# A change to a kernel

A Trainium2 kernel in raw Bass. Each change is traced through the code before it is run; then its result is given, and at the end why.

## The inputs

From the reference program:

~~~python
kernel_name = 'mk_conv_attn_hybrid_d2_conv_nhwc256_r2_b9772a'
~~~

The reference program's inputs, by name, type and shape:

~~~text
x: float32 [8, 32, 32, 128]
L0_conv_dw1: float32 [128]
L0_conv_pw1: float32 [128, 128]
L0_conv_b1: float32 [128]
L0_conv_dw2: float32 [128]
L0_conv_pw2: float32 [128, 128]
L0_conv_b2: float32 [128]
L0_conv_gamma: float32 [1]
L1_attn_W_in: float32 [584, 128]
L1_attn_conv_w: float32 [320, 4]
L1_attn_conv_b: float32 [320]
L1_attn_dt_bias: float32 [8]
L1_attn_A_log: float32 [8]
L1_attn_Dp: float32 [8]
L1_attn_gnorm_w: float32 [256]
L1_attn_norm_w: float32 [128]
L1_attn_W_out: float32 [128, 256]
L1_ffn_router_w: float32 [8, 128]
L1_ffn_w1: float32 [8, 341, 128]
L1_ffn_w2: float32 [8, 128, 341]
L1_ffn_w3: float32 [8, 341, 128]
~~~

## The kernel

This version passes the check below. Parts that the changes do not touch are left out, as marked.

~~~python
import concourse.bass as bass
from concourse import mybir
from contextlib import ExitStack
def conv_attn_ssm_moe(nc, x, xT, dw1, pw1, b1, dw2, pw2, b2, gamma, w_zdt, w_xbc, conv_w, conv_b,
                      dt_bias, a_log, d_skip, gnorm_w, norm_w, w_outT, routerT, w1T, w3T, w2T, out):
    fp32, bf16, f32r = mybir.dt.float32, mybir.dt.bfloat16, mybir.dt.float32r
    ALU, ACT, AX = mybir.AluOpType, mybir.ActivationFunctionType, mybir.AxisListType
    P = 128
    TILES = x.shape[0] // P
    NT = 8
    SEQ = NT * P
    C = x.shape[1]
    H, HD, NS = 8, 32, 32
    DI = H * HD
    TAPS = 4
    LAG = 6
    ATANH = [1.0, 0.33333157962211934, 0.20012429465084794, 0.1398064909942622, 0.14087686162896493]
    E, TOP = 8, 2
    HID = w1T.shape[2]
    HC = [(P * k, min(P, HID - P * k)) for k in range(-(-HID // P))]
    TOKENS = TILES * P
    SPLIT = 6
    PARTS = (SPLIT * NT, TILES - SPLIT * NT)
    REGION = [tiles * P + P for tiles in PARTS]
    FIRST_ROW = [0, E * REGION[0] + E * P]
    COUNT = [TOP * tiles + E for tiles in PARTS]
    FIRST_SLOT = [0, COUNT[0]]
    SLOTS = sum(COUNT)
    ROWS = FIRST_ROW[1] + E * REGION[1] + E * P
    ROW = C + 2
    GROUP = 4
    DIGITS = GROUP + 2
    PAD = TOP * TOKENS
    LN_EPS, RMS_EPS, FLT_EPS = 1e-5, 1e-5, 1.1920928955078125e-07
    ctx = ExitStack()
    with ctx:
        def sb(name, shape, dt=fp32):
            return ctx.enter_context(nc.sbuf_tensor(name, shape, dt))
        def ps(name, shape, dt=fp32):
            return ctx.enter_context(nc.psum_tensor(name, shape, dt))
        def sem(name):
            return ctx.enter_context(nc.semaphore(name))
# ... lines 43 to 47 left out
        HP = P // 2
        pickm = sb("pickm", [P, 16, HP], bf16)
        pick = sb("pick", [P, 16, P], bf16)
        mhalf = sb("mhalf", [P, 2])
# ... lines 52 to 60 left out
        XT, X = sb("XT", [P, SEQ]), sb("X", [P, NT, C])
        QH, QL = sb("QH", [P, 2, SEQ], f32r), sb("QL", [P, 2, SEQ], f32r)
        V = sb("V", [P, NT, C])
        PR, PT = sb("PR", [P, SEQ]), sb("PT", [P, SEQ])
        NM, RS, RG = sb("NM", [P, NT]), sb("RS", [P, NT]), sb("RG", [P, NT])
        TA = sb("TA", [P, NT, C])
        BN = sb("BN", [P, NT, 6])
        MV = sb("MV", [P, NT, 2])
        st = sb("st", [P, 2, 7, 4])
        XN = sb("XN", [P, 2, C])
        TR = sb("TR", [P, NT, C])
        XNT = sb("XNT", [P, 2 * P])
        XBC = sb("XBC", [P, 3, TAPS - 1 + SEQ])
        CV, TH = sb("CV", [P, 3, 2 * P]), sb("TH", [P, 3, 2 * P])
        SX = sb("SX", [P, 2, 3, 2 * P])
        CTP = sb("CTP", [P, 2, 2 * P])
        TZ = sb("TZ", [P, 2, DI])
        SZ = sb("SZ", [P, 3, 2, DI])
        dts = sb("dts", [P, 10, 2, H])
        DT = sb("DT", [P, 2, 2, H])
        CT = sb("CT", [P, 2, 2, H])
        ECUM, ETOT, DEC = (sb(n, [P, 2, 2, H]) for n in ("ECUM", "ETOT", "DEC"))
# ... lines 83 to 86 left out
        XDT = sb("XDT", [P, 2, DI + HD])
        XW, YO, Y2 = (sb(n, [P, DI]) for n in ("XW", "YO", "Y2"))
        YG = sb("YG", [P, DI])
        BNAT, GT = sb("BNAT", [P, P]), sb("GT", [P, P])
        ED, M = sb("ED", [P, H, P]), sb("M", [P, H, P])
        ST, STE = sb("ST", [P, DI]), sb("STE", [P, DI])
        SQ, SS = sb("SQ", [P, DI]), sb("SS", [P, 1])
        RY = sb("RY", [P, 2, 2])
        YT = sb("YT", [P, 2, P])
# ... lines 96 to 98 left out
        NMN = sb("NMN", [P, 2, NT])
        XA = sb("XA", [P, TOP, NT, ROW])
        rT = sb("rT", [P, E])
        XR, LR = (sb(n, [P, NT, E]) for n in ("XR", "LR"))
        RB = sb("RB", [P, E])
        LG, PB, SA = (sb(n, [P, NT, E]) for n in ("LG", "PB", "SA"))
        OHS = sb("OHS", [P, NT, E], bf16)
        PM = sb("PM", [P, TOP, NT, E])
        OH = sb("OH", [P, TOP, NT, E])
        M8 = sb("M8", [P, NT, 8])
        IX = sb("IX", [P, NT, 8], mybir.dt.uint32)
        IXF = sb("IXF", [P, NT, TOP])
        r8 = sb("r8", [P, 6, NT])
        OFF, OFFE = sb("OFF", [P, E]), sb("OFFE", [P, E])
        iota8, ebase = sb("iota8", [P, E]), sb("ebase", [P, 2, E])
        TOK = sb("TOK", [P, NT])
        SLF = sb("SLF", [P, TOP, NT])
        SL = sb("SL", [P, TOP, NT], mybir.dt.uint32)
        ZT = XA[:].rearrange("p a t c -> p (a t) c")
        ZI = sb("ZI", [P, 2, E], mybir.dt.uint32)
        pidx = sb("pidx", [P, 1])
        NTE, CTE = sb("NTE", [P, E]), sb("CTE", [P, E])
        NTI = sb("NTI", [P, E], mybir.dt.int32)
        itile = sb("itile", [P, SLOTS])
        GE = [a[:, 0:n * E].rearrange("p (t e) -> p t e", e=E) for a, n in zip((TA[:].rearrange("p t c -> p (t c)"), SX[:].rearrange("p a m t -> p (a m t)")), COUNT)]
        TB = sb("TB", [P, 3, SLOTS])
        EXPERT = sb("EXPERT", [P, SLOTS + DIGITS])
        DIGS = sb("DIGS", [P, SLOTS + 1])
        TBI = sb("TBI", [P, 2, SLOTS + 1], mybir.dt.int32)
        W1, W3 = sb("W1", [P, E * HID]), sb("W3", [P, E * HID])
        W2 = sb("W2", [P, E, len(HC), C])
        GX = sb("GX", [P, GROUP, ROW])
        GXT = TA[:, 0:2, :]
        HP3 = P * len(HC)
        SH = XT[:, 0:2 * HP3].rearrange("p (a h) -> p a h", a=2)
        WS = XBC[:].rearrange("p m t -> p (m t)")[:, 0:4 * HID].rearrange("p (a w h) -> p a w h", a=2, w=2)
        HT = V[:].rearrange("p t c -> p (t c)")[:, 0:2 * len(HC) * P].rearrange("p (a k t) -> p a k t", a=2, t=P)
        YE = sb("YE", [P, GROUP, C])
        DIX = sb("DIX", [P, GROUP, 1], mybir.dt.uint32)
        GATE = sb("GATE", [P, GROUP, 1])
        xg = nc.dram_tensor("rows_by_expert", [ROWS, ROW], fp32, kind="Internal").ap()
        zt = nc.dram_tensor("padding_rows", [E * P, ROW], fp32, kind="Internal").ap()
        yg = nc.dram_tensor("results_by_choice", [PAD + 2 * E * P, C], fp32, kind="Internal").ap()
        pX, pY = ps("pX", [P, 2 * 512]), ps("pY", [P, 2 * 512])
        pa, pb, pc, pd = (ps(n, [P, 512]) for n in ("pa", "pb", "pc", "pd"))
        S = {}
        wide = lambda a, k: a[:, k * SEQ:(k + 1) * SEQ]
        rows_ = XA[:].rearrange("p a t c -> p (a t c)")
        heads = lambda a: a[:].rearrange("p h t -> p (h t)")
        Y01 = [[PR[:], PT[:]], [heads(ED), heads(M)], [TR[:].rearrange("p t c -> p (t c)"), X[:].rearrange("p t c -> p (t c)")],
               [rows_[:, 0:SEQ], rows_[:, SEQ:2 * SEQ]]]
        Y01 = [[a.rearrange("p (t c) -> p t c", c=C) for a in two] for two in Y01]
        def s(name):
            if name not in S:
                S[name] = sem(name)
            return S[name]
        def upto(eng, name, base, c):
            if not isinstance(base, int):
                eng.wait_ge(s(name), base + c)
            elif base + c > 0:
                eng.wait_ge(s(name), min(base + c, TILES))
        def rows_written(c_, b):
            n = b // NT + 1
            return (s(f"scattered{c_}"), 16 * NT * n) if n <= SPLIT else (s(f"late{c_}"), 16 * NT * (n - SPLIT))
        def apart(eng):
            eng.sem_inc(s("apart"), 1)
        class Steps:
            def __init__(self, eng, name, base, c, tiles, per_tile):
                self.eng, self.sem, self.n = eng, s(name), 0
                self.start, self.total = base * per_tile + c * per_tile, tiles * per_tile
            def did(self, ins, last=False):
                self.n += 1
                assert self.n < self.total
                if last:
                    ins.then_inc(self.sem, self.total - self.n + 1)
                    self.n = self.total
                else:
                    ins.then_inc(self.sem, 1)
            def settle(self):
                self.eng.wait_ge(self.sem, self.start + self.n)
            def then(self, ins, last=False):
                self.did(ins, last)
                self.settle()
        def there(base, c):
            return not isinstance(base, int) or 0 <= base + c < TILES
        def experts_of(eng, t):
            packed = eng.value_load(TBI[0:1, 1, bass.ds(t, 1)], min_val=0, max_val=E ** DIGITS - 1)
            return [packed // E ** j % E for j in range(DIGITS)]
        block = ctx.enter_context(nc.Block())
        def batches(eng, step):
            for i in range(TILES + NT):
                step(i // NT * NT, i % NT)
        PIECES = {1: 0, 2: 1, 3: 2, 4: 3}
        LATE_ROWS = {g: (2 * (g - 5), 2 * (g - 5) + 1) for g in range(5, 5 + NT)}
        TABLE = {25: 0, 27: 1, 29: 2, 31: 3, 33: 4, 35: 5}
        LEAD, TURN = 13, FIRST_SLOT[1] // GROUP - 1
        GROUPS = SLOTS // GROUP
        ADDS = {TURN + 5 + b: b for b in range(SPLIT)}
        HALF = NT * C // 2
        def slot_groups(eng, group, between):
            for g in range(LEAD):
                group(g * GROUP)
                between(g)
            with eng.Fori(LEAD * GROUP, (TURN - 1) * GROUP + 1, GROUP) as t:
                group(t)
            for g in range(TURN, GROUPS):
                group(g * GROUP)
                between(g)
        NLOAD = 1 + 4 + 2 + 3 + 3 + 2 + 1 + 1
        @block.sync
        def _(sp):
            def load(dst, src):
                sp.dma_start(dst, src).then_inc(s("loaded"), 16)
# ... lines 212 to 235 left out
            def load_expert(dst, src):
                sp.dma_start(dst, src).then_inc(s("experts_loaded"), 16)
# ... lines 238 to 246 left out
            def load_xT(n):
                sp.wait_ge(s("v_ps"), n * NT)
                sp.dma_start(XT[:], xT[n * P:n * P + P, :]).then_inc(s("xT_loaded"), 16)
# ... lines 250 to 255 left out
            def fill_up(p_, experts):
                sp.wait_ge(s("zi_ready"), p_ + 1)
                for x_ in experts:
                    first = FIRST_ROW[p_] + x_ * REGION[p_]
                    row = sp.value_load(ZI[0:1, p_, x_:x_ + 1], min_val=first, max_val=first + REGION[p_] - P)
                    sp.dma_start(xg[bass.ds(row, P), :], zt[x_ * P:x_ * P + P, :]).then_inc(s("filled_up"), 16)
            def rows_complete(p_):
                sp.wait_ge(s("table_ready"), p_ + 1)
                for c_ in range(TOP):
                    sp.wait_ge(*rows_written(c_, (SPLIT - 1) * NT if p_ == 0 else TILES - NT))
                sp.wait_ge(s("filled_up"), 16 * E * (p_ + 1))
            def fetch(t, j):
                row = sp.value_load(TBI[0:1, 0, bass.ds(t + j, 1)], min_val=0, max_val=ROWS - P)
                if not (isinstance(t, int) and t == 0):
                    sp.wait_ge(s("gxt_ps"), t + j + 1 - GROUP)
                    sp.wait_ge(s("dix_ready"), t + j + 1 - GROUP)
                sp.dma_start(GX[:, j, :], xg[bass.ds(row, P), :]).then_inc(s(f"gx{j}_loaded"), 16)
            def fetches(t):
                for j in range(GROUP):
                    fetch(t, j)
            def results_written(slots):
                for j in range(GROUP):
                    sp.wait_ge(s(f"ye{j}_scattered"), 16 // GROUP * slots)
            def y_load(b, h):
                for c_ in range(TOP):
                    first = b * NT * P + h * NT // 2 * P + c_ * TOKENS
                    src = yg[first:first + NT // 2 * P, :].rearrange("(t p) c -> p t c", p=P)
                    sp.dma_start(Y01[b % len(Y01)][c_][:, h * NT // 2:(h + 1) * NT // 2, :], src).then_inc(s(f"y{b % len(Y01)}{h}_loaded"), 16)
# ... lines 284 to 314 left out
        def _(pe):
            mm = nc.tensor.matmul
            def project_q(halves):
                for h in halves:
                    mm(pX[:, 512 * h:512 * h + 512], pw1s[:], XT[:, 512 * h:512 * h + 512], start=True, stop=True).then_inc(s("q_ps"), NT // 2)
            def project_v():
                for j in range(NT):
                    last = mm(pX[:, P * j:P * j + P], XT[:, P * j:P * j + P], pw2s[:], start=True, stop=True)
                last.then_inc(s("v_ps"), NT)
            def step(base, i):
                o, k, e, d = i - 1, i - LAG, i - LAG - 1, i - 5
                fa, fb = i - 3, i - 4
# ... lines 327 to 330 left out
                if there(base, o):
# ... lines 332 to 335 left out
                    for j in range(NT):
                        last = nc.tensor.transpose(pY[:, P * j:P * j + P], PR[:, P * j:P * j + P], ident[:])
                    last.then_inc(s("pT_ps"), 1)
                if there(base, i):
                    upto(pe, "q_ready", base, NT)
# ... lines 341 to 360 left out
                if there(base, e):
# ... lines 362 to 370 left out
                    for m in range(2):
                        last = mm(y_heads[:, 4 * m:4 * m + 4, 0:HD], SX[:, (e // 2) % 2, m, P * (e % 2):P * (e % 2) + P], diagD[:, m, :], start=False, stop=True, skip_group_check=True)
                    last.then_inc(s("ydiag_ps"), 1)
                if there(base, k):
                    upto(pe, "bc_ready", base, k + 1)
                    upto(pe, "t_ready", base, o)
                    for m in range(3):
                        last = nc.tensor.transpose(pa[:, P * m:P * m + P], SX[:, par, m, tk], ident[:])
                    mm(pa[:, 3 * P:4 * P], SX[:, par, 2, tk], CTP[:, par, tk], start=True, stop=True, skip_group_check=True).then_inc(s("xs_ready"), 1)
                if there(base, k):
                    upto(pe, "ct3_ready", base, k + 1)
# ... lines 382 to 490 left out
            pe.wait_ge(s("consts"), 1)
            batches(pe, step)
            pe.wait_ge(s("experts_loaded"), 16 * 5)
            pe.wait_ge(s("table_ready"), 1)
            def x_T(t, j):
                j, t = j % GROUP, t + j // GROUP * GROUP
                pe.wait_ge(s(f"gx{j}_loaded"), t * 4 + 16)
                nc.tensor.transpose(pa[:, 0:P], GX[:, j, 0:C], ident[:]).then_inc(s("gxt_ps"), 1)
            def hidden(n, par, between):
                pe.wait_ge(s("gxt_ready"), n)
                pe.wait_ge(s("w1_ready"), n)
                for k, (h0, hn) in enumerate(HC):
                    last = mm(pX[0:hn, 512 * par + P * k:512 * par + P * k + P], WS[:, par, 0, h0:h0 + hn], GXT[:, par, :], start=True, stop=True, skip_group_check=True)
                last.then_inc(s("h1_ps"), 1)
                between()
                pe.wait_ge(s("w3_ready"), n)
                for k, (h0, hn) in enumerate(HC):
                    last = mm(pY[0:hn, 512 * par + P * k:512 * par + P * k + P], WS[:, par, 1, h0:h0 + hn], GXT[:, par, :], start=True, stop=True, skip_group_check=True)
                last.then_inc(s("h3_ps"), 1)
            def result(n, par, expert):
                pe.wait_ge(s("hh_ready"), n)
                if not isinstance(n, int) or n > 2:
                    pe.wait_ge(s("ye_ready"), n - 2)
                else:
                    pe.wait_ge(s("st_ready"), TILES)
                    pe.wait_ge(s("yo_ready"), TILES)
                    pe.wait_ge(s("t2_ready"), TILES)
                for k, (h0, hn) in enumerate(HC):
                    last = mm((pd, pb)[par][:, 0:C], HT[0:hn, par, k, :], W2[0:hn, bass.ds(expert, 1), k, :], start=k == 0, stop=k == len(HC) - 1)
                last.then_inc(s("y_ps"), 1)
            def group(t):
                experts = experts_of(pe, t)
                for j in range(GROUP):
                    def between():
                        if not (isinstance(t, int) and t + j == SLOTS - 1):
                            x_T(t, j + 1)
                    hidden(t + j + 1, j % 2, between)
                    if not (isinstance(t, int) and t + j == 0):
                        result(t + j, (j - 1) % 2, experts[j])
            def between(g):
                if g in PIECES:
                    step(TILES + NT, PIECES[g])
                if g == TURN - 1:
                    pe.wait_ge(s("table_ready"), 2)
            for name in ("gT_ready", "t_ready", "bnat_ready", "expD_ready", "nm_ready", "xdt_ready"):
                pe.wait_ge(s(name), TILES)
            x_T(0, 0)
            slot_groups(pe, group, between)
            result(SLOTS, 1, experts_of(pe, SLOTS)[0])
        @block.scalar
        def _(act):
            A = nc.scalar.activation
            for dst, src in ((pcol[:, 4:5], gamma.rearrange("(a n) -> a n", a=1).broadcast_to([P, 1])), (pcol[:, 0:1], dw1.rearrange("(p a) -> p a", a=1)), (pw1s[:], pw1), (pcol[:, 2:3], b1.rearrange("(p a) -> p a", a=1)),
                             (pcol[:, 1:2], dw2.rearrange("(p a) -> p a", a=1)), (pw2s[:], pw2)):
                act.dma_start(dst, src).then_inc(s("q_loaded"), 16)
            def take_q(base, halves):
                for h in halves:
                    q = slice(512 * h, 512 * h + 512)
                    act.wait_ge(s("q_ps"), base + NT // 2 + NT // 2 * h)
                    A(QH[:, base // NT % 2, q], pX[:, q], ACT.Identity, bias=pcol[:, 2:3]).then_inc(s("qh_ready"), NT // 2)
            def step(base, i):
                o, k, e, d = i - 1, i - LAG, i - LAG - 1, i - 5
                fa, fb = i - 3, i - 4
# ... lines 554 to 556 left out
                if there(base, o):
                    upto(act, "pT_ps", base, o + 1)
                    upto(act, "o_ps", base, o)
                    A(PT[:], pY[:], ACT.Copy).then_inc(s("pt_act"), 1)
# ... lines 561 to 564 left out
                if front_b:
                    for j in range(2):
                        upto(act, "z_ps", base, fb + j + 1)
                        upto(act, "sz_ready", base, fb)
                        A(TZ[:, j, :], (pb, pd)[j][:, 0:DI], ACT.Tanh).then_inc(s("tz_ready"), 1)
                if i == 7 and there(base, -NT):
                    upto(act, "rstd2_first", base, 0)
# ... lines 572 to 578 left out
                if front_a and base == 0:
                    upto(act, "norm_ready", base, fa + 2)
                    upto(act, "xnT_ps", base, fa)
                    for j in range(2):
                        last = A(XN[:, j, :], TA[:, fa % NT + j, :], ACT.Identity, bias=st[:, (fa // 2) % 2, 5, 2 + j:3 + j], scale=st[:, (fa // 2) % 2, 4, 2 + j:3 + j])
                    last.then_inc(s("xn_ready"), 2)
                if there(base, i):
                    upto(act, "nm_ready", base, i + 1)
                    upto(act, "pT_ps", base, i)
                    upto(act, "rg_ready", base, i - 1)
                    A(PR[:], pX[:], ACT.Exp, bias=NM[:, i:i + 1], accum_out=RS[:, i:i + 1]).then_inc(s("exp_ready"), 1)
                if i % 2 == 0 and there(base, k):
                    upto(act, "sx_ready", base, k + 2)
                    A(CTP[0:NS, kpar, :], SX[NS:2 * NS, kpar, 2, :], ACT.Copy).then_inc(s("bc_ready"), 2)
                if there(base, k):
                    upto(act, "xs_ready", base, k + 1)
# ... lines 595 to 611 left out
                if there(base, e):
                    upto(act, "yg_ready", base, e + 1)
                    upto(act, "sst_ready", base, e)
                    A(SQ[:], YG[:], ACT.Square, accum_out=SS[:]).then_inc(s("ss_ready"), 1)
                if there(base, k):
                    upto(act, "d_ps", base, k + 1)
# ... lines 618 to 630 left out
                if front_b:
                    upto(act, "t2_ready", base, fb - 6)
                    for j in range(2):
                        last = A(TR[:, fb % NT + j, :], TA[:, fb % NT + j, :], ACT.Identity, bias=st[:, (fb // 2) % 2, 5, j:j + 1], scale=st[:, (fb // 2) % 2, 6, j:j + 1])
                    last.then_inc(s("tr_ready"), 2)
                if i in (4, 6) and there(base, NT):
                    take_q(base + NT, [i // 6])
# ... lines 638 to 665 left out
            def normed(base, tiles):
                for j in tiles:
                    last = A(XA[:, 0, j, 0:C], T2[:, base + j, :], ACT.Identity, bias=rs2[:, 2, j:j + 1], scale=rs2[:, 1, j:j + 1])
                last.then_inc(s("xa_ready"), len(tiles))
# ... lines 670 to 672 left out
            act.wait_ge(s("masks"), 1)
            batches(act, step)
            def rows_T(n, par):
                act.wait_ge(s("gxt_ps"), n)
                A(GXT[:, par, :], pa[:, 0:P], ACT.Copy).then_inc(s("gxt_ready"), 1)
            def weights(par, expert):
                A(WS[:, par, 0, :], W1[:, bass.ds(expert * HID, HID)], ACT.Copy).then_inc(s("w1_ready"), 1)
            def silu(n, par):
                act.wait_ge(s("h1_ps"), n)
                A(SH[:, par, :], pX[:, 512 * par:512 * par + HP3], ACT.Silu).then_inc(s("silu_ready"), 1)
            def gate(t, j):
                n = t + j + 1
                act.wait_ge(s("y_ps"), n)
                act.wait_ge(s("dix_ready"), n)
                if not (isinstance(t, int) and t == 0):
                    act.wait_ge(s(f"ye{j}_scattered"), t * 4)
                A(YE[:, j, :], (pd, pb)[j % 2][:, 0:C], ACT.Copy, scale=GATE[:, j, 0:1]).then_inc(s("ye_ready"), 1)
            def group(t):
                experts = experts_of(act, t)
                for j in range(GROUP):
                    if not (isinstance(t, int) and t + j == SLOTS - 1):
                        weights((j + 1) % 2, experts[j + 2])
                        rows_T(t + j + 2, (j + 1) % 2)
                    silu(t + j + 1, j % 2)
                    if j >= 2:
                        gate(t, j - 2)
                    elif not (isinstance(t, int) and t == 0):
                        gate(t - GROUP, GROUP + j - 2)
            A(SQ[:, 0:1], SQ[:, 0:1], ACT.Silu)
            act.wait_ge(s("experts_loaded"), 16 * 5)
            act.wait_ge(s("table_ready"), 1)
            weights(0, experts_of(act, 0)[1])
            rows_T(1, 0)
            def store(b, h):
                tiles = slice(b * NT + h * NT // 2, b * NT + (h + 1) * NT // 2)
                act.dma_start(out.rearrange("(t p) c -> p t c", p=P)[:, tiles, :], T2[:, tiles, :]).then_inc(s("stored"), 16)
            def between(g):
                if g in PIECES:
                    step(TILES + NT, PIECES[g])
                if g == TURN - 1:
                    act.wait_ge(s("table_ready"), 2)
                if g - 1 in ADDS:
                    act.wait_ge(s("added"), 2 * ADDS[g - 1] + 2)
                    for h in range(2):
                        store(ADDS[g - 1], h)
            slot_groups(act, group, between)
            for j in (2, 1):
                gate(SLOTS - GROUP, GROUP - j)
            for b in range(GROUPS - TURN - 6, TILES // NT):
                for h in range(2):
                    act.wait_ge(s("added"), 2 * b + h + 1)
# ... lines 724 to 726 left out
        def _(pool):
# ... lines 728 to 731 left out
            for t, v in ((wx[:, DI + 2 * NS:], 0.0), (CTP[:], 0.0), (XBC[:, :, 0:TAPS - 1], 0.0), (CT3[:], 0.0),
                         (ST[:], 0.0), (XDT[:, :, DI:], 0.0), (ones[:], 1.0), (onesb[:], 1.0), (mhalf[:], -0.5)):
                g.memset(t, v)
            g.memset(tri[:], 1.0)
# ... lines 736 to 777 left out
            SPREAD = {(3, 3): (0, 1), (4, 2): (2, 3), (5, 2): (4, 5, 6, 7), (7, 2): (8, 9, 10), (0, 2): (11, 12), (1, 2): (13, 14, 15)}
            LATE = {(3, 3): (0, 1), (4, 2): (2, 3), (5, 2): (4, 5, 6, 7, 8), (6, 3): (9, 10, 11, 12), (7, 2): (13, 14, 15)}
            norming = {}
            def norm_for_experts(base, a, b):
# ... lines 782 to 796 left out
                last.then_inc(s("rstd2_ready" if b == NT else "rstd2_first"), NT)
            def step(base, i):
                o, k, e = i - 1, i - LAG, i - LAG - 1
                fn = i - 2
                par, half = (k // 2) % 2, k % 2
                b = base - (2 if i > 2 else 3) * NT
                def scatters(place):
                    if b >= 0 and (b < TILES - 2 * NT or i > 2) and b < TILES - NT:
                        for j in (SPREAD if b < TILES - 2 * NT else LATE).get((i, place), ()):
                            scatter_rows(b, j)
# ... lines 807 to 830 left out
                if there(base, e):
# ... lines 832 to 834 left out
                    g.tensor_scalar(RY[:, 0, 0:1], SS[:], 1.0 / DI, RMS_EPS, ALU.mult, ALU.add).then_inc(s("sst_ready"), 1)
                    upto(pool, "sst_ready", base, e + 1)
                    g.tensor_tensor(RY[:, 1, 0:1], RY[:, 0, 0:1], mhalf[:, 0:1], ALU.pow).then_inc(s("ry_ready"), 1)
                scatters(2)
                if i == 6 and there(base, -NT):
# ... lines 840 to 846 left out
                if i % 2 == 0 and there(base, fn):
                    mean, var = MV[:, fn % NT:fn % NT + 2, 0], MV[:, fn % NT:fn % NT + 2, 1]
                    upto(pool, "mv_ready", base, fn + 2)
                    steps = Steps(pool, "norm_steps", base, fn, 2, 2)
                    upto(pool, "tr_ready", base, fn)
                    apart(pool)
                    g.tensor_scalar(st[:, (fn // 2) % 2, 0, 0:2], var, 1.0, LN_EPS, ALU.mult, ALU.add)
                    g.tensor_scalar(NMN[:, (base + fn) // NT % 2, fn % NT:fn % NT + 2], mean, -1.0, 0.0, ALU.mult, ALU.add)
                    steps.then(g.tensor_scalar(st[:, (fn // 2) % 2, 0, 2:4], var, 1.0 + FLT_EPS, LN_EPS * FLT_EPS, ALU.mult, ALU.add))
                    steps.then(g.tensor_tensor(st[:, (fn // 2) % 2, 4, 0:4], st[:, (fn // 2) % 2, 0, 0:4], mhalf[:, 0:1].broadcast_to([P, 4]), ALU.pow), True)
                    apart(pool)
                    g.tensor_scalar(st[:, (fn // 2) % 2, 6, 0:2], st[:, (fn // 2) % 2, 4, 0:2], 1.0, 1.0, ALU.mult, ALU.add)
# ... lines 859 to 865 left out
            def bias_x(base, h):
                pool.wait_ge(s(f"x{h}_loaded"), 2 * base + 16)
                g.tensor_tensor(X[:, 4 * h:4 * h + 4, :], X[:, 4 * h:4 * h + 4, :], b2b[:, None, :].broadcast_to([P, 4, C]), ALU.add).then_inc(s("x_biased"), 4)
            def scatter_rows(b, j):
                g.indirect_dma_start(xg, bass.IndirectOffsetOnAxis(ap=SL[:, j // NT, j % NT:j % NT + 1], axis=0), XA[:, j // NT, j % NT, :], None).then_inc(rows_written(j // NT, b)[0], 16)
            pool.wait_ge(s("loaded"), 16 * NLOAD)
            pool.wait_ge(s("b2_scaled"), 1)
            bias_x(0, 0)
            bias_x(0, 1)
            batches(pool, step)
            def put(t, j):
                pool.wait_ge(s("ye_ready"), t + j + 1)
                apart(pool)
                g.indirect_dma_start(yg, bass.IndirectOffsetOnAxis(ap=DIX[:, j, :], axis=0), YE[:, j, :], None).then_inc(s(f"ye{j}_scattered"), 16)
            def group(t):
                for j in range(GROUP):
                    put(t, j)
            def between(g):
                if g in PIECES:
                    step(TILES + NT, PIECES[g])
                for j in LATE_ROWS.get(g, ()):
                    scatter_rows(TILES - NT, j)
            slot_groups(pool, group, between)
        @block.vector
        def _(dve):
            v = nc.vector
            tt, ts, stt = v.tensor_tensor, v.tensor_scalar, v.scalar_tensor_tensor
            def take_ql(base, halves):
                for h in halves:
                    q = slice(512 * h, 512 * h + 512)
                    dve.wait_ge(s("qh_ready"), base + NT // 2 + NT // 2 * h)
                    stt(QL[:, base // NT % 2, q], pX[:, q], pcol[:, 2:3], QH[:, base // NT % 2, q].bitcast(fp32), ALU.add, ALU.subtract).then_inc(s("q_ready"), NT // 2)
            bc = lambda a: a[:, :, None].broadcast_to([P, NT, E])
            routing = {}
            def logits(base):
                routing[base - NT] = Steps(dve, "route_steps", base, -NT, NT, 4)
                upto(dve, "rstd2_ready", base, 0)
                tt(LG[:], LR[:], bc(rs2[:, 1, :]), ALU.mult)
                routing[base - NT].did(tt(SA[:], bc(rs2[:, 3, :]), RB[:, None, :].broadcast_to([P, NT, E]), ALU.mult))
            def centred(b):
                routing[b].settle()
                routing[b].did(tt(LG[:], LG[:], SA[:], ALU.add))
            def logits_max(b):
                routing[b].settle()
                routing[b].did(v.tensor_reduce(r8[:, 0, :], LG[:], AX.X, ALU.max))
            def below(b):
                routing[b].settle()
                tt(LG[:], LG[:], bc(r8[:, 0, :]), ALU.subtract).then_inc(s("lsub_ready"), NT)
            def sums(b):
                upto(dve, "pexp_ready", b, NT)
                routing[b].did(v.tensor_reduce(r8[:, 1, :], PB[:], AX.X, ALU.add))
            def inverse_sums(b):
                routing[b].settle()
                routing[b].did(v.reciprocal(r8[:, 2, :], r8[:, 1, :]))
            def shares(b):
                routing[b].settle()
                routing[b].did(tt(PB[:], PB[:], bc(r8[:, 2, :]), ALU.mult))
            def best(b, js):
                routing[b].settle()
                apart(dve)
                for j in js:
                    last = v.max(M8[:, j, :], PB[:, j, :])
                routing[b].did(last)
            def best_index(b, js):
                routing[b].settle()
                apart(dve)
                for j in js:
                    last = v.max_index(IX[:, j, :], M8[:, j, :], PB[:, j, :])
                routing[b].did(last)
            def chosen(b):
                routing[b].settle()
                routing[b].did(v.tensor_copy(IXF[:], IX[:, :, 0:TOP]))
            def one_hots(b):
                routing[b].settle()
                for c_ in range(TOP):
                    last = tt(OH[:, c_], iota8[:, None, :].broadcast_to([P, NT, E]), bc(IXF[:, :, c_]), ALU.is_equal)
                routing[b].did(last)
            def both_hot(b):
                routing[b].settle()
                tt(OHS[:], OH[:, 0], OH[:, 1], ALU.add).then_inc(s("onehot_ready"), NT)
            def both_best(b):
                if b > 0:
                    dve.wait_ge(*rows_written(1, b - NT))
                v.tensor_copy(XA[:, 0, :, C + 1], TOK[:])
                ts(XA[:, 1, :, C + 1], TOK[:], float(TOKENS), None, ALU.add)
                routing[b].did(tt(r8[:, 3, :], M8[:, :, 0], M8[:, :, 1], ALU.add))
            def not_zero(b):
                routing[b].settle()
                routing[b].did(ts(r8[:, 4, :], r8[:, 3, :], 1e-9, None, ALU.add))
                ts(TOK[:], TOK[:], float(NT * P), None, ALU.add)
            def inverse(b):
                routing[b].settle()
                routing[b].did(v.reciprocal(r8[:, 5, :], r8[:, 4, :]))
            def gates(b):
                routing[b].settle()
                for c_ in range(TOP):
                    last = tt(XA[:, c_, :, C], M8[:, :, c_], r8[:, 5, :], ALU.mult)
                last.then_inc(s("xb_ready"), NT)
            def places(b):
                upto(dve, "places_ps", b, NT)
                bank = pb if b < TILES - NT else pc
                routing[b].did(tt(SA[:], bank[:, 2 * P + 2 * E:2 * P + 2 * E + NT * E].rearrange("p (a b) -> p a b", b=E), OFF[:, None, :].broadcast_to([P, NT, E]), ALU.add))
            def next_places(b):
                routing[b].settle()
                bank = pb if b < TILES - NT else pc
                tt(OFF[:], bank[:, 2 * P + 2 * E + NT * E:2 * P + 3 * E + NT * E], OFF[:], ALU.add)
            def keep_offsets():
                v.tensor_copy(OFFE[:], OFF[:]).then_inc(s("off_kept"), 1)
            def second_offsets():
                dve.wait_ge(s("off_kept"), 1)
                v.tensor_copy(OFF[:], ebase[:, 1])
            def rows(b):
                routing[b].settle()
                routing[b].then(tt(PM[:], OH[:], SA[:, None, :, :].broadcast_to([P, TOP, NT, E]), ALU.mult))
                routing[b].then(v.tensor_reduce(SLF[:], PM[:], AX.X, ALU.add), True)
                v.tensor_copy(SL[:], SLF[:]).then_inc(s("slots_ready"), NT)
            tables = {}
            def table_counts(p_):
                tables[p_] = Steps(dve, "table_steps", p_, 0, 1, 64)
                then, kept = tables[p_].then, (OFFE, OFF)[p_]
                if p_ == 1:
                    dve.wait_ge(s("route_steps"), 4 * TILES)
                    dve.wait_ge(s("slots_ready"), TILES)
                then(ts(NTE[:], kept[:], pidx[:, 0:1], 1.0, ALU.add, ALU.add))
                then(tt(CTE[:], kept[:], ebase[:, p_], ALU.subtract))
                v.tensor_copy(ZI[:, p_], NTE[:]).then_inc(s("zi_ready"), 1)
                dve.wait_ge(s("zi_ready"), p_ + 1)
                then(ts(NTE[:], CTE[:], 1.0 / P, (P - 1) / P - 63.5 / P, ALU.mult, ALU.add))
                then(v.tensor_copy(NTI[:], NTE[:]))
                then(v.tensor_copy(NTE[:], NTI[:]))
            def table_firsts(p_):
                then = tables[p_].then
                then(v.tensor_copy(CTE[:, 0:1], NTE[:, 0:1]))
                for x_ in range(1, E):
                    then(tt(CTE[:, x_:x_ + 1], CTE[:, x_ - 1:x_], NTE[:, x_:x_ + 1], ALU.add))
            def table_slots(p_):
                then, n = tables[p_].then, COUNT[p_]
                by = lambda a: a[:, None, :].broadcast_to([P, n, E])
                done, own = TB[:, 0, 0:n], itile[:, 0:n]
                upto(dve, "tr_ready", TILES, 0)
                upto(dve, "ydiag_ps", TILES, 0)
                then(tt(GE[p_][:], own[:, :, None].broadcast_to([P, n, E]), by(CTE), ALU.is_ge))
                then(v.tensor_reduce(done, GE[p_][:], AX.X, ALU.add))
            def table_tiles(p_):
                then, n = tables[p_].then, COUNT[p_]
                by = lambda a: a[:, None, :].broadcast_to([P, n, E])
                tile, own = TB[:, 1, 0:n], itile[:, 0:n]
                then(tt(GE[p_][:], GE[p_][:], by(NTE), ALU.mult))
                then(v.tensor_reduce(tile, GE[p_][:], AX.X, ALU.add))
                then(tt(tile, own, tile, ALU.subtract))
            def table_experts(p_):
                then, n, first = tables[p_].then, COUNT[p_], FIRST_SLOT[p_]
                done, tile, row = (TB[:, k, 0:n] for k in range(3))
                then(ts(tile, tile, float(P), float(FIRST_ROW[p_]), ALU.mult, ALU.add))
                then(stt(row, done, float(REGION[p_]), tile, ALU.mult, ALU.add))
                then(ts(EXPERT[:, 1 + first:1 + first + n], done, float(E - 1), None, ALU.min))
            def table_digits(p_):
                then, n, first = tables[p_].then, COUNT[p_], FIRST_SLOT[p_]
                row = TB[:, 2, 0:n]
                a, z = (0, TURN * GROUP) if p_ == 0 else (TURN * GROUP, SLOTS + 1)
                then(v.tensor_copy(DIGS[:, a:z], EXPERT[:, DIGITS - 1 + a:DIGITS - 1 + z]))
                for j in range(DIGITS - 2, -1, -1):
                    then(stt(DIGS[:, a:z], DIGS[:, a:z], float(E), EXPERT[:, j + a:j + z], ALU.mult, ALU.add))
                v.tensor_copy(TBI[:, 0, first:first + n], row)
                then(v.tensor_copy(TBI[:, 1, a:z], DIGS[:, a:z]), True)
                v.nop().then_inc(s("table_ready"), 1)
            def step(base, i):
# ... lines 1033 to 1041 left out
                CUM, TOT = CT[:, 0], CT[:, 1]
                def conv(tap, m):
                    fo = (d % NT) * P
                    return stt(CV[:, m, :], XBC[:, m, fo + tap:fo + tap + 256], cw[:, m, tap:tap + 1], CV[:, m, :], ALU.mult, ALU.add)
# ... lines 1046 to 1059 left out
                if i % 2 == 0 and there(base, k):
                    upto(dve, "th_ready", base, k + 2)
                    stt(SX[:, par].rearrange("p a b -> p (a b)"), TH[:].rearrange("p a b -> p (a b)"), 1.0, CV[:].rearrange("p a b -> p (a b)"), ALU.add, ALU.mult).then_inc(s("sx_ready"), 2)
                if front_b:
                    for j in range(2):
                        bank = (pb, pd)[j]
                        upto(dve, "tz_ready", base, fb + j + 1)
                        stt(SZ[:, fslot, j, :], TZ[:, j, :], 1.0, bank[:, 0:DI], ALU.add, ALU.mult).then_inc(s("sz_ready"), 1)
                        ts(XR[:, (fb + j) % NT, :], bank[:, DI + H:DI + H + E], st[:, fpar, 6, j:j + 1], st[:, fpar, 6, 2 + j:3 + j], ALU.mult, ALU.mult)
                        tt(dts[:, 0, j, :], bank[:, DI:DI + H], hrow[:, 0, :], ALU.add).then_inc(s("u_ready"), 1)
                if there(base, e):
                    upto(dve, "ydiag_ps", base, e + 1)
                    upto(dve, "yg_ready", base, e)
                    y_heads = pc[:].rearrange("p (h w) -> p h w", h=H)[:, :, 0:HD]
# ... lines 1074 to 1184 left out
                if there(base, o):
                    upto(dve, "rg_ready", base, o + 1)
                    upto(dve, "o_ps", base, o + 1)
                    if o % 4 == 0:
                        upto(dve, "x_biased", base, o + 4)
                    stt(TA[:, o % NT, :], pa[:, 0:C], RG[:, o % NT:o % NT + 1], X[:, o % NT, :], ALU.mult, ALU.add).then_inc(s("t_ready"), 1)
                if i == 2 and routes:
                    upto(dve, "out_ps", base, e + 1)
                    places(b)
                if there(base, e):
                    upto(dve, "out_ps", base, e + 1)
                    upto(dve, "ry_ready", base, e + 1)
                    upto(dve, "tr_ready", base, e + 1)
                    stt(LR[:, e % NT, :], pb[:, C:C + E], RY[:, 1, 0:1], XR[:, e % NT, :], ALU.mult, ALU.add)
                if i == 2 and routes:
# ... lines 1200 to 1205 left out
                if there(base, o):
                    upto(dve, "t_ready", base, o + 1)
                    v.bn_stats(BN[:, o % NT, :], TA[:, o % NT, :]).then_inc(s("bn_ready"), 1)
                if there(base, e):
                    upto(dve, "t2_ready", base, e + 1)
# ... lines 1211 to 1223 left out
                if base == 0 and i == 4:
                    dve.wait_ge(s("woT_ps"), 1)
                    v.tensor_copy(SQ[:], pd[:, 0:256]).then_inc(s("woT_ready"), 1)
                if i in (4, 6) and there(base, NT):
                    take_ql(base + NT, [i // 6])
# ... lines 1229 to 1238 left out
                if there(base, k):
                    if k % NT != 0:
                        upto(dve, "ste_ready", base, k + 1)
                        tt(ST[0:NS, :], STE[0:NS, :], pd[0:NS, DI:2 * DI], ALU.add).then_inc(s("st_ready"), 1)
                    else:
                        upto(dve, "state_ps", base, k + 1)
                        v.tensor_copy(ST[0:NS, :], pd[0:NS, DI:2 * DI]).then_inc(s("st_ready"), 1)
                        v.nop().then_inc(s("yo_ready"), 1)
                if base == (SPLIT + 1) * NT and i == 3:
                    keep_offsets()
                if base == (SPLIT + 1) * NT and i == 4:
                    second_offsets()
                if base == TILES and i == 4:
                    table_counts(0)
                    table_firsts(0)
                if base == TILES and i == 5:
                    table_slots(0)
                    table_tiles(0)
                if base == TILES and i == 6:
                    table_experts(0)
                    table_digits(0)
            dve.wait_ge(s("q_loaded"), 16 * 6)
            ts(pw1s[:], pw1s[:], pcol[:, 0:1], None, ALU.mult)
            ts(pw2s[:], pw2s[:], pcol[:, 1:2], pcol[:, 4:5], ALU.mult, ALU.mult).then_inc(s("q_setup"), 1)
            take_ql(0, [0, 1])
            dve.wait_ge(s("loaded"), 16 * NLOAD)
            dve.wait_ge(s("consts"), 1)
            dve.wait_ge(s("a_exp"), 1)
            ts(b2b[:], b2b[:], pcol[:, 4:5], None, ALU.mult).then_inc(s("b2_scaled"), 1)
            ts(hrow[:, 1, :], hrow[:, 1, :], -1.0, None, ALU.mult)
            ts(wz[:, 0:DI], wz[:, 0:DI], pcol[:, 3:4], 0.5, ALU.mult, ALU.mult)
# ... lines 1270 to 1280 left out
            dve.wait_ge(s("iotas"), 4)
            batches(dve, step)
            def gated(n, par):
                dve.wait_ge(s("silu_ready"), n)
                dve.wait_ge(s("h3_ps"), n)
                tt(HT[:, par].rearrange("p k t -> p (k t)"), SH[:, par, :], pY[:, 512 * par:512 * par + HP3], ALU.mult).then_inc(s("hh_ready"), 1)
            def weights(par, expert):
                v.tensor_copy(WS[:, par, 1, :], W3[:, bass.ds(expert * HID, HID)]).then_inc(s("w3_ready"), 1)
            def take_gates(t, j):
                dve.wait_ge(s(f"gx{j}_loaded"), t * 4 + 16)
                if not (isinstance(t, int) and t == 0):
                    dve.wait_ge(s(f"ye{j}_scattered"), t * 4)
                v.tensor_copy(DIX[:, j, :], GX[:, j, C + 1:C + 2])
                v.tensor_copy(GATE[:, j, :], GX[:, j, C:C + 1]).then_inc(s("dix_ready"), 1)
            def group(t):
                experts = experts_of(dve, t)
                for j in range(GROUP):
                    if not (isinstance(t, int) and t + j == SLOTS - 1):
                        weights((j + 1) % 2, experts[j + 2])
                    gated(t + j + 1, j % 2)
                    take_gates(t, j)
                    if isinstance(t, int) and t // GROUP in ADDS:
                        add(ADDS[t // GROUP], j)
                    if isinstance(t, int) and t + j in TABLE:
                        (table_counts, table_firsts, table_slots, table_tiles, table_experts, table_digits)[TABLE[t + j]](1)
            dve.wait_ge(s("experts_loaded"), 16 * 5)
            dve.wait_ge(s("table_ready"), 1)
            weights(0, experts_of(dve, 0)[1])
            def add(b, part):
                y0, y1 = (Y01[b % len(Y01)][c_].rearrange("p t c -> p (t c)") for c_ in range(TOP))
                t2 = T2[:, b * NT:b * NT + NT, :].rearrange("p t c -> p (t c)")
                h = part % 2
                cols = slice(h * HALF, h * HALF + HALF)
                if part < 2:
                    dve.wait_ge(s(f"y{b % len(Y01)}{h}_loaded"), 16 * TOP * (b // len(Y01) + 1))
                    tt(y0[:, cols], y0[:, cols], y1[:, cols], ALU.add).then_inc(s("y_added"), 1)
                else:
                    dve.wait_ge(s("y_added"), 2 * b + h + 1)
                    tt(t2[:, cols], t2[:, cols], y0[:, cols], ALU.add).then_inc(s("added"), 1)
            def between(g):
                if g in PIECES:
                    step(TILES + NT, PIECES[g])
                if g == TURN - 1:
                    dve.wait_ge(s("table_ready"), 2)
            slot_groups(dve, group, between)
            for b in range(SPLIT, TILES // NT):
                for h in range(2):
                    add(b, h)
                    add(b, h + 2)
def kernel(**inputs):
    import numpy as _np
    import concourse.bacc as _bacc
    from concourse import mybir as _mybir
    from concourse.bass_utils import run_bass_kernel_spmd as _run
# ... lines 1335 to 1358 left out
    for name, v in laid_out.items():
        v = _np.ascontiguousarray(v)
        arrays[f"in_{name}_dram"] = v
        args.append(nc.dram_tensor(f"in_{name}_dram", v.shape, _mybir.dt.from_np(v.dtype), kind="ExternalInput").ap())
    out = nc.dram_tensor("out_dram", (batch * height * width, chans), _mybir.dt.from_np(x.dtype), kind="ExternalOutput").ap()
# ... lines 1364 to 1367 left out
~~~

## The check

Each version is built for the chip and then run in the instruction-level simulator with its race detector on. The run must end, and the outputs must be finite and agree with the reference within bounds. A version can fail by a data race, a semaphore race, a deadlock, NaN or inf, wrong values, a read of memory that it has not written, or a refusal by the build. The simulator fills memory that was never written with NaN and refuses most reads of bytes that still belong to an earlier tile.

## Change 1, to the kernel above

~~~diff
--- before.py
+++ after.py
@@ -120,7 +120,7 @@
         NTE, CTE = sb("NTE", [P, E]), sb("CTE", [P, E])
         NTI = sb("NTI", [P, E], mybir.dt.int32)
         itile = sb("itile", [P, SLOTS])
-        GE = [a[:, 0:n * E].rearrange("p (t e) -> p t e", e=E) for a, n in zip((TA[:].rearrange("p t c -> p (t c)"), SX[:].rearrange("p a m t -> p (a m t)")), COUNT)]
+        GE = [a[:, 0:n * E].rearrange("p (t e) -> p t e", e=E) for a, n in zip((PR[:], SX[:].rearrange("p a m t -> p (a m t)")), COUNT)]
         TB = sb("TB", [P, 3, SLOTS])
         EXPERT = sb("EXPERT", [P, SLOTS + DIGITS])
         DIGS = sb("DIGS", [P, SLOTS + 1])
@@ -186,12 +186,12 @@
             return [packed // E ** j % E for j in range(DIGITS)]
         block = ctx.enter_context(nc.Block())
         def batches(eng, step):
-            for i in range(TILES + NT):
+            for i in range(TILES + NT - 1):
                 step(i // NT * NT, i % NT)
-        PIECES = {1: 0, 2: 1, 3: 2, 4: 3}
-        LATE_ROWS = {g: (2 * (g - 5), 2 * (g - 5) + 1) for g in range(5, 5 + NT)}
-        TABLE = {25: 0, 27: 1, 29: 2, 31: 3, 33: 4, 35: 5}
-        LEAD, TURN = 13, FIRST_SLOT[1] // GROUP - 1
+        PIECES = {1: (TILES, 7), 2: (TILES + NT, 0), 3: (TILES + NT, 1), 4: (TILES + NT, 2), 5: (TILES + NT, 3)}
+        LATE_ROWS = {g: (2 * (g - 6), 2 * (g - 6) + 1) for g in range(6, 6 + NT)}
+        TABLE = {29: 0, 31: 1, 33: 2, 35: 3, 37: 4, 39: 5}
+        LEAD, TURN = 14, FIRST_SLOT[1] // GROUP - 1
         GROUPS = SLOTS // GROUP
         ADDS = {TURN + 5 + b: b for b in range(SPLIT)}
         HALF = NT * C // 2
@@ -529,7 +529,7 @@
                         result(t + j, (j - 1) % 2, experts[j])
             def between(g):
                 if g in PIECES:
-                    step(TILES + NT, PIECES[g])
+                    step(*PIECES[g])
                 if g == TURN - 1:
                     pe.wait_ge(s("table_ready"), 2)
             for name in ("gT_ready", "t_ready", "bnat_ready", "expD_ready", "nm_ready", "xdt_ready"):
@@ -708,7 +708,7 @@
                 act.dma_start(out.rearrange("(t p) c -> p t c", p=P)[:, tiles, :], T2[:, tiles, :]).then_inc(s("stored"), 16)
             def between(g):
                 if g in PIECES:
-                    step(TILES + NT, PIECES[g])
+                    step(*PIECES[g])
                 if g == TURN - 1:
                     act.wait_ge(s("table_ready"), 2)
                 if g - 1 in ADDS:
@@ -882,7 +882,7 @@
                     put(t, j)
             def between(g):
                 if g in PIECES:
-                    step(TILES + NT, PIECES[g])
+                    step(*PIECES[g])
                 for j in LATE_ROWS.get(g, ()):
                     scatter_rows(TILES - NT, j)
             slot_groups(pool, group, between)
@@ -1002,8 +1002,7 @@
                 then, n = tables[p_].then, COUNT[p_]
                 by = lambda a: a[:, None, :].broadcast_to([P, n, E])
                 done, own = TB[:, 0, 0:n], itile[:, 0:n]
-                upto(dve, "tr_ready", TILES, 0)
-                upto(dve, "ydiag_ps", TILES, 0)
+                upto(dve, ("pT_ps", "ydiag_ps")[p_], TILES, 0)
                 then(tt(GE[p_][:], own[:, :, None].broadcast_to([P, n, E]), by(CTE), ALU.is_ge))
                 then(v.tensor_reduce(done, GE[p_][:], AX.X, ALU.add))
             def table_tiles(p_):
@@ -1248,13 +1247,14 @@
                     keep_offsets()
                 if base == (SPLIT + 1) * NT and i == 4:
                     second_offsets()
-                if base == TILES and i == 4:
+                if base == TILES and i == 1:
                     table_counts(0)
                     table_firsts(0)
-                if base == TILES and i == 5:
+                if base == TILES and i == 2:
                     table_slots(0)
+                if base == TILES and i == 3:
                     table_tiles(0)
-                if base == TILES and i == 6:
+                if base == TILES and i == 4:
                     table_experts(0)
                     table_digits(0)
             dve.wait_ge(s("q_loaded"), 16 * 6)
@@ -1319,7 +1319,7 @@
                     tt(t2[:, cols], t2[:, cols], y0[:, cols], ALU.add).then_inc(s("added"), 1)
             def between(g):
                 if g in PIECES:
-                    step(TILES + NT, PIECES[g])
+                    step(*PIECES[g])
                 if g == TURN - 1:
                     dve.wait_ge(s("table_ready"), 2)
             slot_groups(dve, group, between)
~~~

### Trace

1. Hunks in order.
 - `GE` for part 0 moves from `TA` to `PR[:]`. Part 1 stays in `SX`.
 - `batches` loses its last trip. `PIECES` holds (base, i) pairs for groups 1 to 5, `LATE_ROWS` starts at 6, `TABLE` runs 29 to 39, `LEAD` is 14.
 - PE, Act, Pool and DVE `between` call `step(*PIECES[g])`.
 - `table_slots` waits on `pT_ps` (part 0) or `ydiag_ps` (part 1), replacing `tr_ready` and `ydiag_ps`.
 - Part 0's table moves from i = 4, 5, 6 of base TILES to i = 1 to 4.

2. Sizes. The tail loop `range(GROUPS - TURN - 6, TILES // NT)` and the splits fit TILES = 64, which is assumed here (the setup is not printed). Then PARTS = (48, 16), COUNT = [104, 40], SLOTS = 144, TURN = 25, GROUPS = 36. `GE[0]` needs 104*8 = 832 fp32 columns and `PR` has SEQ = 1024. `GE[1]` needs 320 of 1536. Both fit, and nothing is allocated.

3. Does the loop split still cover every group? The lead covers g = 0..13, slots 0..55. `Fori(56, 97, 4)` takes 56, 60, ..., 96, which is groups 14..24. The tail takes 25..35. `LATE_ROWS` keys 6..13 lie below 14. `TABLE` slots 29..39 lie in groups 7..9, where `t` is an int. No group or row pair is dropped.

4. Is any step lost? `range(71)` ends at i = 70, which is step(64, 6). Then g = 1 runs (64, 7), and g = 2..5 run (72, 0..3). Engines calling `between` as printed keep every step. The sync block's lines 284 to 314 are left out, so whether it uses `batches` cannot be checked.

5. Who still uses `PR` when DVE writes `GE[0]` at step(64, 2)? The printed writer is the Act `Exp`, last for tile 63 at step(56, 7). The printed reader is PE's `nc.tensor.transpose(pY[...], PR[...])` for o = -1 at step(64, 0), whose last instruction raises `pT_ps` to 64. The DVE wait is `upto(dve, "pT_ps", 64, 0)`, which is `wait_ge(64)`. PE matmuls complete in program order (the Trainium skill, TensorE page), so that count covers all eight transposes, and the transposes follow the exp they read. PE's step(64, 0) needs nothing from DVE's step(64, 2), so no cycle forms. The wait is placed correctly.

6. `Y01[0]` also aliases `PR`. Its load reads results from experts that start only after `table_ready`. In `table_digits` the last `then` settles before `v.nop().then_inc(table_ready)`, and the reads of `GE[0]` settled earlier. The load's exact wait is unprinted, but the data it loads lies behind that chain.

7. Is part 0's table input ready at (64, 1)? `keep_offsets` fills `OFFE` at base 56, i = 3, and `second_offsets` waits for `off_kept`. Later `next_places` touches only `OFF`. `NTE`, `CTE` and `NTI` are DVE's own, with a settle after each write. The order counts, firsts, slots, tiles, experts, digits is kept. `Steps(..., 1, 64)` sees the same number of instructions.

8. Does the earlier `fill_up(0)` collide with scatters? `zi_ready` reaches 1 sooner, but its rows start past the kept offsets, one P-row band per expert. The scatters of b = 40 write counted rows before them. `rows_complete(0)` still waits for scatters, filling and table.

9. The early `table_ready` used to follow DVE step(64, 6); now it follows (64, 4). What loses protection?
 - `GXT` in `TA`: DVE's `bn_stats` on tile 63 ran at (64, 0). Act's own `TR` reads precede in its queue.
 - `WS` in `XBC`: SX for tiles 62 and 63 is formed at (64, 4) before the table call, and the convolutions before that.
 - `pa`: PE still waits for `gT_ready`, `t_ready`, `bnat_ready`, `xdt_ready` and others at TILES before `x_T(0, 0)`.
 - `pd`, `pb`: `result(1)` waits `hh_ready`, produced by DVE after its whole `batches`, so the tile-63 `LR` read of `pb` at (64, 6) lies before it in a strict FIFO queue; `st_ready`, `yo_ready` and `t2_ready` at TILES are also waited.
 - `pY` waits `w3_ready`, also after DVE's batches.
 `pX` is written after `gxt_ready`, after Act's batches; its printed DVE readers are the early `QL` ones.

10. Part 1 drops `tr_ready`. `GE[1]` is in `SX`, whose last printed PE reader raises `ydiag_ps`; Act's `CTP` copy and the `pa` transposes of `SX` come before that. `TA` is no longer involved. The `SX` reuse remains protected.

11. Now the delayed step(64, 7) as a deadlock question. Visible conditions for o = 6, k = 1, e = 0 all give base + c ≥ 64, so the tile pipeline does nothing. What remains is Act's `rstd2_first` wait, Pool's `LATE` rows 13..15 for b = 48, and routing parts left out.
 Pool reaches between(1) only after `put` of slot 7, which needs `ye_ready` 8. Act raises that by `gate(4, 3)` in group 2, j = 1, after its own step(64, 7). So Act must not wait on Pool's step(64, 7). `rstd2_first` appears to come from Pool's `if i == 6 and there(base, -NT)` block, but that call is unprinted.

12. May DVE wait on Pool's step(64, 7), say for `rstd2_ready` or `late1`? `ye_ready` 8 needs `y_ps` 8, hence PE `hidden(9)` and `result(8)`: `w3_ready` 9, `hh_ready` 8 and `dix_ready` 8 all come from DVE group 1. Act's `rows_T(11)` needs `gxt_ps` 11, issued inside `hidden(10)` before its `w3_ready` 10 wait. `fetch` of slot 10 needs `dix_ready` 7. So `ye_ready` 8 comes without DVE's group 2, and Pool proceeds. A DVE wait there resolves. Act's step(72, 0) follows group 2, hence follows `ye_ready` 8, so it can use Pool's (64, 7).

13. `both_best(56)` waits `late1` ≥ 128, completed by rows 13..15 at Pool's (64, 7); b = 56 rows start at g = 6, after piece (72, 3) at g = 5. Act's `XA` choice 0 depends on rows 0..7, issued by (64, 5). The count cannot be met by the later rows.

14. `table_counts(1)` runs at slot 29, group 7, after DVE's last piece at g = 5; `route_steps` 256 and `slots_ready` 64 come from that. Part 1 ends at slot 39, far before TURN - 1 = 24. `zi_ready` 2 moves from group 6 to group 7: a sync `fill_up(1)` placed before group 7's fetches would hang, but its place is left out.

15. Weighing. No printed line gives a fault. The riskiest new access is DVE's write of `GE[0]` over `PR`, closed by the `pT_ps` wait at 64. The remaining risk is a hang in unprinted lines: sync's place for `fill_up(1)`, or where `rstd2_first` is raised. The forecast is that the version passes.

Verdict before the run: it passes the check (chance of passing: 75 in 100).

### Result

The version failed with a data race.

~~~text
RaceCondition: Single-core race (core 0)
READ(SQ) without proper synchronization with prior op WRITE(SQ) which is Activation instruction #1188, but this READ is only synchronized with Activation instructions through #1187.
Prior Instruction I-14383 : ACT Activation wait:S[sst_ready]>=63 out=[dt.float32@SQ_set:[[256, 128], [1, 256]], dt.float32@SS_set:[[1, 128], [1, 1]]] in=[dt.float32@YG_set:[[256, 128], [1, 256]], 0, 1, 0] func=ActivationFunctionType.Square  update:S[ss_ready]++1
Current Instruction I-14386 : ACT Activation out=[dt.float32@SQ_set:[[256, 128], [1, 1]]] in=[dt.float32@SQ_set:[[256, 128], [1, 1]], 0, 1, 0] func=ActivationFunctionType.Silu 
~~~

## Trying a fix

The message sets Act's one-column `ACT.Silu` on `SQ`, I-14386, against Act's earlier `ACT.Square`, I-14383, which writes all of `SQ`. The Square is Activation instruction #1188, and the Silu is synchronized only through #1187. The Square's wait `sst_ready` >= 63 makes it tile 63: e = -1 in step(64, 6). Queue order does not cover this read after write. Before the change, step(64, 7) lay between them, and its `upto(act, "rstd2_first", base, 0)` likely stood behind Pool's use of `ss_ready` 64. `range(TILES + NT - 1)` moves that step into `PIECES`, behind the Silu. The repair can show Act that this Square has completed. Its own count does so: one `ss_ready` per tile, 64 at the end, awaited just before the Silu. Restoring the trip would undo the change. No other printed engine restarts on such a scratch tile after `batches`.

~~~diff
--- before.py
+++ after.py
@@ -699,4 +699,5 @@
                     elif not (isinstance(t, int) and t == 0):
                         gate(t - GROUP, GROUP + j - 2)
+            act.wait_ge(s("ss_ready"), TILES)
             A(SQ[:, 0:1], SQ[:, 0:1], ACT.Silu)
             act.wait_ge(s("experts_loaded"), 16 * 5)
~~~

Tile 63's Square raises `ss_ready` to TILES when it completes, so the wait orders its write of `SQ` before the Silu. The Square is already issued ahead of the wait on the same engine, so no deadlock can come from it, and no later printed increment disturbs the count. No memory is added. What remains is a second fault hidden behind the first: a hang over sync's unprinted place for `fill_up(1)`, or another ordering that step(64, 7) used to supply. Chance of passing: 76 in 100.

The patched version deadlocked.

~~~text
DeadlockException: Deadlock detected!
simulate(): machine quiescent with 9 timeline(s) still parked — deadlock:
  Core 0: PL waits for ACT, ACT waits for DVE, DVE waits for PL.
  The program has branches, so an instruction said to be still to come may never run.
  Core 0: PL is stuck at I-18868 (EventSemaphore, just before kernel.py:880): ye_ready (Sem196) is 6 and must be >= 7. ACT I-14600 (Activation, kernel.py:689) would add 1, but comes 12 instructions after I-14571, where ACT is stuck; 97 more instructions would add to it.
  Core 0: ACT is stuck at I-14571 (EventSemaphore, just before kernel.py:656): lsub_ready (Sem218) is 56 and must be >= 64. DVE I-24647 (TensorTensor, kernel.py:914) would add 8, but comes 5 instructions after I-24640, where DVE is stuck.
[cut]
~~~

### A second try, on top of the first

The run shows the `SQ` fault gone; a cycle behind it now shows. `ye_ready` 7 is `gate(4, 2)`, which Act issues in group 2, so Act's wait for `lsub_ready` 64 sits in its step(64, 7), at `between(1)`. DVE's `below(56)` supplies 64. DVE is stuck five instructions ahead, on Pool: Pool's puts up to slot 5 satisfy all of group 1's `ye{j}_scattered` waits, so DVE is in step(64, 7) too, likely at `rstd2_ready`; the message is cut there. Pool runs step(64, 7) only after put of slot 7, which needs `ye_ready` 8. The entry `1: (TILES, 7)` in `PIECES` set this off. Pool must run that step before group 1's puts, yet after slots 0 to 3, whose scatters the others await in group 1. That place is `between(0)`.

~~~diff
--- before.py
+++ after.py
@@ -883,5 +883,7 @@
                     put(t, j)
             def between(g):
-                if g in PIECES:
+                if g == 0:
+                    step(*PIECES[1])
+                elif g > 1 and g in PIECES:
                     step(*PIECES[g])
                 for j in LATE_ROWS.get(g, ()):
~~~

Pool reaches `between(0)` with `ye_ready` 4, which Act's gates in group 1 supply before its step(64, 7). DVE and Act reach that step with only slots 0 to 3 scattered, so Pool may also wait for them there. Pool's order of steps among themselves, and of its `scatter_rows` calls among themselves, is unchanged. The pieces (72, 0) to (72, 3) stay aligned on the four engines as before the change. The unprinted place of `fill_up(1)` and a further hidden race remain the risks. Chance of passing: 77 in 100.

The patched version passed the check.

The run confirms both patches together; the patched version was not run on a chip. Both faults are cured: the wait orders Square before Silu, and Pool's step(64, 7) loses only its deferral behind group 1. "Pool must run that step before group 1's puts" is too strong: slots 4 and 5 need only `ye_ready` 5 and 6. That it has to follow slots 0 to 3, and `rstd2_ready`, were guesses at left-out lines. That DVE's missing count comes from Pool's `step(64, 7)` was inferred as well, since the message is cut there; the passing run bears it out.

## Why change 1 failed

Two rules decide the case. Program order on Act does not cover a read after a write; the message shows it, and the Trainium skill's VectorE page agrees, reporting stale same-engine reads, one of a ScalarE accumulator output. Before the change, the waits of `step(64, 7)` likely carried Pool's use of `SS` back to Act; that link is partly unprinted.

The second rule: a step whose signals other engines await in their own copy of it cannot stand behind a count that is raised only after those waits. Before the change PE, Act, Pool and DVE ran `step(64, 7)` inside `batches`, ahead of every `put`, so Pool owed nothing to a `gate` when it ran it.

On a chip (not run) a stale read would only alter the Silu's value, and no printed later line consumes `SQ`; `SS` is untouched. The cycle of waits does not rest on the checker: it would hang there as well.

The trace in hindsight. Step 11 quoted the Act `rstd2_first` wait and asked only whether moving it could hang; it did not ask what that wait had been ordering. Step 4 counted steps as kept, though one had moved past the code between `batches` and `slot_groups`. No step visited `A(SQ[:, 0:1], SQ[:, 0:1], ACT.Silu)`. With i = 6, e = -1 writes `SQ` for tile 63, and the next printed Act instruction after the loop reads it without a wait; those printed lines were enough to suspect the race.

Step 11 rightly required that Act not wait on Pool's `step(64, 7)`, and left it open for unprinted lines. Step 12 then concluded that a DVE wait there resolves. That is false: Act's `gate(4, 2)` and `gate(4, 3)` lie behind its own `step(64, 7)`, which waits on DVE, so `ye_ready` 8 does not come without that step. The second run showed this cycle through DVE.

Step 9's "Act's own `TR` reads precede in its queue" also rests on queue order, but for a write after a read (`GXT` into `TA`); the patched version leaves those lines as they are and passed. Step 15's "No printed line gives a fault" is false: the two `SQ` lines gave one. In step 13 the count `late1` 128 holds. The hang that step 14 feared, over `fill_up(1)`, did not occur; the one that came was another.

To carry over. When a loop's last trip is moved later, list the waits it held and check the instructions that now run ahead of it against the earlier accesses that those waits ordered, on the same engine too. A scratch operand of a table-warming activation counts as a real read. Then follow each engine's waits in the moved trip through every other engine, including what now stands in front of the trip on each of them.
